# Message phase: deeper rings for the gathered node rows and the normalised results, with a configurable result depth in SlotNorm and a later scatter

A Trainium2 kernel in raw Bass, reviewed for correctness before it was run.

## The reference

~~~python
import numpy as np
import jax
import jax.numpy as jnp
def _softmax(x, axis=-1):
    return jax.nn.softmax(x, axis=axis)
def _gelu(x):
    return jax.nn.gelu(x, approximate=True)
def _silu(x):
    return jax.nn.silu(x)
def _sigmoid(x):
    return jax.nn.sigmoid(x)
def _layernorm(x, axis=-1, eps=1e-05):
    m = jnp.mean(x, axis=axis, keepdims=True)
    v = jnp.var(x, axis=axis, keepdims=True)
    return (x - m) / jnp.sqrt(v + eps)
def _scatter_add(tgt, idx, src, axis=0):
    return tgt.at[idx].add(src)
def _segment_sum(src, seg, n):
    return jax.ops.segment_sum(src, seg, n)
kernel_name = 'mk_gnn_resnorm_d4_gnn_r64_02f18a'
def setup_inputs(seed: int=0):
    np.random.seed(seed)
    _w = jnp.asarray
    def _rec_inputs():
        import jax
        import jax.numpy as jnp
        _gk = jax.random.key(seed)
        x = -0.000202 + 1 * jax.random.normal(jax.random.fold_in(_gk, 1), (100000, 64), jnp.float32)
        src = jax.random.randint(jax.random.fold_in(_gk, 2), (50000,), 0, 100000, jnp.int32)
        dst = jax.random.randint(jax.random.fold_in(_gk, 3), (50000,), 0, 100000, jnp.int32)
        _o = jnp.argsort(dst, stable=True)
        src = src[_o]
        dst = dst[_o]
        edge_attr_32 = 0.000216709 + 1.00012 * jax.random.normal(jax.random.fold_in(_gk, 12), (50000, 32), jnp.float32)
        edge_attr_64 = -6.74381e-05 + 0.999835 * jax.random.normal(jax.random.fold_in(_gk, 13), (50000, 64), jnp.float32)
        edge_type_10 = jax.random.randint(jax.random.fold_in(_gk, 15), (50000,), 0, 10, jnp.int32)
        return (x, src, dst, edge_attr_32, edge_attr_64, edge_type_10)
    x, src, dst, edge_attr_32, edge_attr_64, edge_type_10 = _rec_inputs()
    def _L0_gnn_setup():
        import jax, jax.numpy as jnp
        import numpy as np
        N_NODES = 100000
        def gcn_conv(x, edge_index, W, b):
            src, dst = (edge_index[0], edge_index[1])
            n = x.shape[0]
            deg = jax.ops.segment_sum(jnp.ones(src.shape[0], dtype=x.dtype), dst, num_segments=n) + 1.0
            dinv = jax.lax.rsqrt(deg)
            h = x @ W
            coef = dinv[src] * dinv[dst]
            msg = h[src] * coef[:, None]
            agg = jax.ops.segment_sum(msg, dst, num_segments=n)
            agg = agg + h * (dinv * dinv)[:, None]
            return agg + b
        key = jax.random.key(seed)
        k0, k1, k2, k3 = jax.random.split(key, 4)
        d_in, d_hid, d_out = (64, 128, 64)
        n_edges = 25000
        x = jax.random.normal(k0, (N_NODES, d_in), dtype=jnp.float32)
        edge_index = jax.random.randint(k1, (2, n_edges), 0, N_NODES, dtype=jnp.int32)
        W1 = jax.random.normal(k2, (d_in, d_hid), dtype=jnp.float32) / np.sqrt(d_in)
        b1 = jnp.zeros((d_hid,), dtype=jnp.float32)
        W2 = jax.random.normal(k3, (d_hid, d_out), dtype=jnp.float32) / np.sqrt(d_hid)
        b2 = jnp.zeros((d_out,), dtype=jnp.float32)
        return {'x': x, 'edge_index': edge_index, 'W1': W1, 'b1': b1, 'W2': W2, 'b2': b2}
    _L0_gnn_all = _L0_gnn_setup()
    _L0_gnn_in = {k: v for k, v in _L0_gnn_all.items() if k in ('W1', 'b1', 'W2', 'b2')}
    del _L0_gnn_all
    def _L1_gnn_setup():
        import jax, jax.numpy as jnp
        import numpy as np
        N_NODES = 100000
        N_EDGES = 25000
        IN_FEAT = 64
        OUT_FEAT = 64
        key = jax.random.key(seed)
        ks = jax.random.split(key, 8)
        feature = jax.random.normal(ks[0], (N_NODES, IN_FEAT), dtype=jnp.float32)
        src = jax.random.randint(ks[1], (N_EDGES,), 0, N_NODES, dtype=jnp.int32)
        dst = jax.random.randint(ks[2], (N_EDGES,), 0, N_NODES, dtype=jnp.int32)
        W_out = jax.random.normal(ks[3], (IN_FEAT, OUT_FEAT), dtype=jnp.float32) / np.sqrt(IN_FEAT)
        b_out = jax.random.normal(ks[4], (OUT_FEAT,), dtype=jnp.float32) / np.sqrt(IN_FEAT)
        attn_w = jax.random.normal(ks[5], (2 * OUT_FEAT,), dtype=jnp.float32) / np.sqrt(2 * OUT_FEAT)
        res_W = jax.random.normal(ks[6], (IN_FEAT, OUT_FEAT), dtype=jnp.float32) / np.sqrt(IN_FEAT)
        res_b = jax.random.normal(ks[7], (OUT_FEAT,), dtype=jnp.float32) / np.sqrt(IN_FEAT)
        return {'feature': feature, 'src': src, 'dst': dst, 'W_out': W_out, 'b_out': b_out, 'attn_w': attn_w, 'res_W': res_W, 'res_b': res_b}
    _L1_gnn_all = _L1_gnn_setup()
    _L1_gnn_in = {k: v for k, v in _L1_gnn_all.items() if k in ('W_out', 'b_out', 'attn_w', 'res_W', 'res_b')}
    del _L1_gnn_all
    def _L2_gnn_setup():
        import jax, jax.numpy as jnp
        import numpy as np
        NEG_SLOPE = 0.01
        N_NODES = 100000
        N_EDGES = 1250000
        N_REL = 10
        D = 64
        key = jax.random.key(seed)
        ks = jax.random.split(key, 8)
        return {'nfeat': jax.random.normal(ks[0], (N_NODES, D), dtype=jnp.float32), 'efeat': jax.random.normal(ks[1], (N_EDGES, D), dtype=jnp.float32), 'relation_weight': jax.random.normal(ks[2], (N_REL, D, D), dtype=jnp.float32) * (1.0 / np.sqrt(D)), 'res_fc_w': jax.random.normal(ks[3], (D, D), dtype=jnp.float32) * (1.0 / np.sqrt(D)), 'res_fc2_w': jax.random.normal(ks[4], (D, D), dtype=jnp.float32) * (1.0 / np.sqrt(D)), 'src': jax.random.randint(ks[5], (N_EDGES,), 0, N_NODES, dtype=jnp.int32), 'dst': jnp.sort(jax.random.randint(ks[6], (N_EDGES,), 0, N_NODES, dtype=jnp.int32)), 'etype': jax.random.randint(ks[7], (N_EDGES,), 0, N_REL, dtype=jnp.int32)}
    _L2_gnn_all = _L2_gnn_setup()
    _L2_gnn_in = {k: v for k, v in _L2_gnn_all.items() if k in ('relation_weight', 'res_fc_w', 'res_fc2_w')}
    del _L2_gnn_all
    def _L3_gnn_setup():
        import jax, jax.numpy as jnp
        import numpy as np
        N_NODES = 50000
        N_EDGES = 12500
        D_NODE = 64
        D_EDGE = 32
        D_HID = 128
        def _mlp(x, W1, b1, W2, b2):
            return jax.nn.relu(x @ W1 + b1) @ W2 + b2
        key = jax.random.key(seed)
        ks = jax.random.split(key, 12)
        inp = {'nodes': jax.random.normal(ks[0], (N_NODES, D_NODE), dtype=jnp.float32), 'row': jax.random.randint(ks[1], (N_EDGES,), 0, N_NODES, dtype=jnp.int32), 'col': jax.random.randint(ks[2], (N_EDGES,), 0, N_NODES, dtype=jnp.int32), 'edge_features': jax.random.normal(ks[3], (N_EDGES, D_EDGE), dtype=jnp.float32)}
        d_in_msg = 2 * D_NODE + D_EDGE
        inp['mW1'] = jax.random.normal(ks[4], (d_in_msg, D_HID), dtype=jnp.float32) / np.sqrt(d_in_msg)
        inp['mb1'] = jnp.zeros((D_HID,), dtype=jnp.float32)
        inp['mW2'] = jax.random.normal(ks[5], (D_HID, D_NODE), dtype=jnp.float32) / np.sqrt(D_HID)
        inp['mb2'] = jnp.zeros((D_NODE,), dtype=jnp.float32)
        d_in_upd = 2 * D_NODE
        inp['uW1'] = jax.random.normal(ks[6], (d_in_upd, D_HID), dtype=jnp.float32) / np.sqrt(d_in_upd)
        inp['ub1'] = jnp.zeros((D_HID,), dtype=jnp.float32)
        inp['uW2'] = jax.random.normal(ks[7], (D_HID, D_NODE), dtype=jnp.float32) / np.sqrt(D_HID)
        inp['ub2'] = jnp.zeros((D_NODE,), dtype=jnp.float32)
        return inp
    _L3_gnn_all = _L3_gnn_setup()
    _L3_gnn_in = {k: v for k, v in _L3_gnn_all.items() if k in ('mW1', 'mb1', 'mW2', 'mb2', 'uW1', 'ub1', 'uW2', 'ub2')}
    del _L3_gnn_all
    return {'x': x, 'src': src, 'dst': dst, 'edge_attr_32': edge_attr_32, 'edge_attr_64': edge_attr_64, 'edge_type_10': edge_type_10, 'L0_gnn_W1': _L0_gnn_in['W1'], 'L0_gnn_b1': _L0_gnn_in['b1'], 'L0_gnn_W2': _L0_gnn_in['W2'], 'L0_gnn_b2': _L0_gnn_in['b2'], 'L1_gnn_W_out': _L1_gnn_in['W_out'], 'L1_gnn_b_out': _L1_gnn_in['b_out'], 'L1_gnn_attn_w': _L1_gnn_in['attn_w'], 'L1_gnn_res_W': _L1_gnn_in['res_W'], 'L1_gnn_res_b': _L1_gnn_in['res_b'], 'L2_gnn_relation_weight': _L2_gnn_in['relation_weight'], 'L2_gnn_res_fc_w': _L2_gnn_in['res_fc_w'], 'L2_gnn_res_fc2_w': _L2_gnn_in['res_fc2_w'], 'L3_gnn_mW1': _L3_gnn_in['mW1'], 'L3_gnn_mb1': _L3_gnn_in['mb1'], 'L3_gnn_mW2': _L3_gnn_in['mW2'], 'L3_gnn_mb2': _L3_gnn_in['mb2'], 'L3_gnn_uW1': _L3_gnn_in['uW1'], 'L3_gnn_ub1': _L3_gnn_in['ub1'], 'L3_gnn_uW2': _L3_gnn_in['uW2'], 'L3_gnn_ub2': _L3_gnn_in['ub2']}
def reference(x, src, dst, edge_attr_32, edge_attr_64, edge_type_10, L0_gnn_W1, L0_gnn_b1, L0_gnn_W2, L0_gnn_b2, L1_gnn_W_out, L1_gnn_b_out, L1_gnn_attn_w, L1_gnn_res_W, L1_gnn_res_b, L2_gnn_relation_weight, L2_gnn_res_fc_w, L2_gnn_res_fc2_w, L3_gnn_mW1, L3_gnn_mb1, L3_gnn_mW2, L3_gnn_mb2, L3_gnn_uW1, L3_gnn_ub1, L3_gnn_uW2, L3_gnn_ub2):
    import jax
    import jax.numpy as jnp
    def _L0_gnn_ref(x, edge_index, W1, b1, W2, b2):
        import jax, jax.numpy as jnp
        import numpy as np
        N_NODES = 100000
        def gcn_conv(x, edge_index, W, b):
            src, dst = (edge_index[0], edge_index[1])
            n = x.shape[0]
            deg = jax.ops.segment_sum(jnp.ones(src.shape[0], dtype=x.dtype), dst, num_segments=n) + 1.0
            dinv = jax.lax.rsqrt(deg)
            h = x @ W
            coef = dinv[src] * dinv[dst]
            msg = h[src] * coef[:, None]
            agg = jax.ops.segment_sum(msg, dst, num_segments=n)
            agg = agg + h * (dinv * dinv)[:, None]
            return agg + b
        h = gcn_conv(x, edge_index, W1, b1)
        h = jax.nn.relu(h)
        return gcn_conv(h, edge_index, W2, b2)
    def _L1_gnn_ref(feature, src, dst, W_out, b_out, attn_w, res_W, res_b):
        import jax, jax.numpy as jnp
        import numpy as np
        N_NODES = 100000
        N_EDGES = 25000
        IN_FEAT = 64
        OUT_FEAT = 64
        n = feature.shape[0]
        z = feature @ W_out + b_out
        d = z.shape[1]
        s_src = z @ attn_w[:d]
        s_dst = z @ attn_w[d:]
        e = jax.nn.gelu(s_src[src] + s_dst[dst], approximate=False)
        m = jax.ops.segment_max(e, dst, num_segments=n)
        m = jnp.where(jnp.isfinite(m), m, 0.0)
        ex = jnp.exp(e - m[dst])
        denom = jax.ops.segment_sum(ex, dst, num_segments=n)
        a = ex / jnp.maximum(denom[dst], 1e-20)
        h = jax.ops.segment_sum(a[:, None] * z[src], dst, num_segments=n)
        h = h + (feature @ res_W + res_b)
        return h
    def _L2_gnn_ref(nfeat, efeat, relation_weight, res_fc_w, res_fc2_w, src, dst, etype):
        import jax, jax.numpy as jnp
        import numpy as np
        NEG_SLOPE = 0.01
        N_NODES = 100000
        N_EDGES = 1250000
        N_REL = 10
        D = 64
        n = nfeat.shape[0]
        proj = jnp.einsum('ni,rio->nro', nfeat, relation_weight)
        t_r = proj[src, etype]
        h_r = proj[dst, etype]
        att = jnp.sum(t_r * jnp.tanh(h_r + efeat), axis=-1)
        seg_max = jax.ops.segment_max(att, dst, num_segments=n)
        ex = jnp.exp(att - seg_max[dst])
        seg_sum = jax.ops.segment_sum(ex, dst, num_segments=n)
        a = ex / seg_sum[dst]
        h_nb = jax.ops.segment_sum(nfeat[src] * a[:, None], dst, num_segments=n)
        out = jax.nn.leaky_relu((nfeat + h_nb) @ res_fc_w.T, NEG_SLOPE) + jax.nn.leaky_relu(nfeat * h_nb @ res_fc2_w.T, NEG_SLOPE)
        return out
    def _L3_gnn_ref(nodes, row, col, edge_features, mW1, mb1, mW2, mb2, uW1, ub1, uW2, ub2):
        import jax, jax.numpy as jnp
        import numpy as np
        N_NODES = 50000
        N_EDGES = 12500
        D_NODE = 64
        D_EDGE = 32
        D_HID = 128
        def _mlp(x, W1, b1, W2, b2):
            return jax.nn.relu(x @ W1 + b1) @ W2 + b2
        msg_in = jnp.concatenate([nodes[row], nodes[col], edge_features], axis=-1)
        messages = _mlp(msg_in, mW1, mb1, mW2, mb2)
        aggregated = jax.ops.segment_sum(messages, col, num_segments=nodes.shape[0])
        upd_in = jnp.concatenate([nodes, aggregated], axis=-1)
        return _mlp(upd_in, uW1, ub1, uW2, ub2)
    edge_index = jnp.stack([src, dst])
    x = _layernorm(x + _L0_gnn_ref(x, edge_index, L0_gnn_W1, L0_gnn_b1, L0_gnn_W2, L0_gnn_b2), axis=-1)
    x = _layernorm(x + _L1_gnn_ref(x, src, dst, L1_gnn_W_out, L1_gnn_b_out, L1_gnn_attn_w, L1_gnn_res_W, L1_gnn_res_b), axis=-1)
    x = _layernorm(x + _L2_gnn_ref(x, edge_attr_64, L2_gnn_relation_weight, L2_gnn_res_fc_w, L2_gnn_res_fc2_w, src, dst, edge_type_10), axis=-1)
    x = _layernorm(x + _L3_gnn_ref(x, src, dst, edge_attr_32, L3_gnn_mW1, L3_gnn_mb1, L3_gnn_mW2, L3_gnn_mb2, L3_gnn_uW1, L3_gnn_ub1, L3_gnn_uW2, L3_gnn_ub2), axis=-1)
    return x
_drawn_inputs = setup_inputs
def setup_inputs(seed=0):
    import zlib
    import numpy as np
    out = dict(_drawn_inputs(seed))
    spreads = {'L0_gnn_b1': (0.0, 0.1),
     'L0_gnn_b2': (0.0, 0.1),
     'L3_gnn_mb1': (0.0, 0.373),
     'L3_gnn_mb2': (0.0, 0.1),
     'L3_gnn_ub1': (0.0, 0.1),
     'L3_gnn_ub2': (0.0, 0.1)}
    factors = {}
    for name, (base, spread) in spreads.items():
        noise = np.random.default_rng([zlib.crc32(name.encode()), seed]).standard_normal(out[name].shape)
        drawn = base * np.exp(spread * noise) if base else spread * noise
        out[name] = jnp.asarray(drawn.astype(out[name].dtype))
    for name, factor in factors.items():
        out[name] = (out[name] * factor).astype(out[name].dtype)
    return out
~~~

## The kernel before

This version passed the check below.

Parts that the change does not touch are left out, as marked.

~~~python
from contextlib import ExitStack
import concourse.bass as bass
from concourse import mybir
F32 = mybir.dt.float32
BF16 = mybir.dt.bfloat16
I32 = mybir.dt.int32
F16 = mybir.dt.float16
ALU = mybir.AluOpType
ACT = mybir.ActivationFunctionType
AX_X = mybir.AxisListType.X
P = 128
NODES = 100000
EDGES = 50000
D = 64
HID = 128
DE = 32
RELS = 10
PAIRS = RELS // 2
EPS = 1e-5
SLOPE = 0.01
BLOCKS = 98
ROWS = 8
NODE_BLOCK = P * ROWS
NODE_TAIL = (NODES - (BLOCKS - 1) * NODE_BLOCK) // ROWS
PADDED = BLOCKS * NODE_BLOCK
TILES = 4
EDGE_BLOCK = TILES * P
SLOTS = BLOCKS * EDGE_BLOCK
COLS = BLOCKS * TILES
FULL = EDGES // EDGE_BLOCK
LEFT = EDGES - FULL * EDGE_BLOCK
# ... lines 32 to 34 left out
NOWHERE = 200000
LOW = -1.0e30
CHUNK = 14
NODE_COLS = BLOCKS * ROWS
HALF_COLS = NODE_COLS // 2
HOT = 4
AHEAD = 6
class Signal:
    def __init__(self, ctx, nc, name):
        self.sem = ctx.enter_context(nc.semaphore(name))
# ... lines 45 to 60 left out
class Landing:
    def __init__(self, ctx, nc, name, depth):
        self.sems = [ctx.enter_context(nc.semaphore(f"{name}_{k}")) for k in range(depth)]
# ... lines 64 to 100 left out
GROUP = 7
GROUPS = BLOCKS // GROUP
# ... lines 103 to 111 left out
def build(nc, ctx, ins, out):
    sig = Signals(ctx, nc)
    def sem(name):
        return ctx.enter_context(nc.semaphore(name))
    def sb(c, name, shape, dt=F32):
        return c.enter_context(nc.sbuf_tensor(f"{name}_{sig.phase}", shape, dt))
    def pb(c, name, shape):
        return c.enter_context(nc.psum_tensor(f"{name}_{sig.phase}", shape, F32))
    def dram(name, shape, dt=F32):
        return nc.dram_tensor(name, shape, dt, kind="Internal").ap()
# ... lines 122 to 192 left out
    with ExitStack() as c:
# ... lines 194 to 280 left out
        WEIGHT_LOADS = 36
        ROW_LOADS = 12
        DST_LOADS = 3
# ... lines 284 to 291 left out
        EVEN = FULL // 16 * 16
        with nc.Block() as block:
# ... lines 294 to 313 left out
            def _(dve):
# ... lines 315 to 552 left out
                for wide, at, many, width in ((b2_wide, V_B2, 4, W1), (res_wide, V_RES, ROWS, D), (out_wide, V_OUT, TILES, D),
                                              (ub2_wide, V_UB2, ROWS, D)):
                    vec.tensor_copy(wide[:, :, :], split9[0:3, at:at + width].unsqueeze(1).to_broadcast([3, many, width])).then_inc(*v.one())
                dve.wait_ge(tensor_steps, LONG_MADE)
                vec.tensor_copy(m_w2u[:, :], made_t[0][:, 128:256]).then_inc(*v.one())
# ... lines 558 to 653 left out
            def _(pe):
# ... lines 655 to 672 left out
                pe.wait_ge(vector_steps, made["v1"])
                nc.tensor.matmul(made_t[0][:, 0:D], v1_all[0:D, :], ident[0:D, 0:D], start=True, stop=True).then_inc(tensor_steps, 1)
                pe.wait_ge(weights_in, 16 * WEIGHT_LOADS)
                for k in range(2):
# ... lines 677 to 709 left out
    def real_nodes(table, n):
        return table[n * NODE_BLOCK:min((n + 1) * NODE_BLOCK, NODES), :].rearrange("(p j) d -> p j d", j=ROWS)
    def of_slots(table, b):
        return table[b * EDGE_BLOCK:(b + 1) * EDGE_BLOCK, :].rearrange("(t p) d -> p t d", p=P)
    def cols_of(b):
        return slice(b * TILES, (b + 1) * TILES)
    def over_width(v, parts, rows, width):
        return v.unsqueeze(2).to_broadcast([parts, rows, width])
    class Nodes:
        def __init__(self, c, layer):
            self.layer = layer
            gcn, mlp = layer == "gcn", layer in ("gcn", "update")
# ... lines 722 to 750 left out
            self.inverted, self.ready = sig.get("n_inverted"), sig.get("n_ready")
        def sums(self, n):
            if self.gcn:
                return self.sum_t[n % 2][:, :, 0:4 * W1].rearrange("p g (j d) -> p g j d", d=W1)
# ... lines 755 to 769 left out
        def store(self, sp, n):
            sp.wait_ge(self.ready[n], self.ready.done(n))
            if self.layer == "update":
                sp.dma_start(real_nodes(out, n), self.res[0:real_parts(n), n % 4]).then_inc(self.stored[n], 16)
                return
            to = {"gcn": x1_table, "attention": x2_table, "relations": x3_table}[self.layer]
            sp.dma_start(of_nodes(to, n), self.res[:, n % 4]).then_inc(self.stored[n], 16)
            if self.gcn:
                sp.wait_ge(self.conv_copied[n], self.conv_copied.done(n))
                sp.dma_start(of_nodes(h_table, n), self.conv[:, n % 4]).then_inc(self.conv_stored[n], 16)
        def wait_stored(self, sp):
            for n in range(BLOCKS - 4, BLOCKS):
                sp.wait_ge(self.stored[n], self.stored.done(n))
                if self.gcn:
                    sp.wait_ge(self.conv_stored[n], self.conv_stored.done(n))
# ... lines 785 to 915 left out
        def scale_rows(self, dve, n):
            dve.wait_ge(self.inverted[n], self.inverted.done(n))
            if n >= 4:
                dve.wait_ge(self.stored[n - 4], self.stored.done(n - 4))
            w = self.out_width
            nc.vector.tensor_tensor(self.res[:, n % 4].rearrange("p (g j) d -> p g j d", g=2), self.sums(n),
                                    self.scale[:, n % 2].rearrange("p (g j) -> p g j", g=2).unsqueeze(3).to_broadcast([P, 2, 4, w]),
                                    ALU.mult).then_inc(self.ready[n], 1)
    def own_phase():
        with ExitStack() as c:
# ... lines 926 to 933 left out
            with nc.Block() as block:
                @block.gpsimd
                def _(pool):
                    def gather(n):
                        if n >= 4:
                            pool.wait_ge(scaled_made[n - 4], scaled_made.done(n - 4))
                        if n >= 4:
                            pool.wait_ge(rooted_made[n - 4], rooted_made.done(n - 4))
                        for t in range(TILES):
                            nc.gpsimd.indirect_dma_start(
                                out=rows[:, n % 4, t, :], out_offset=None, in_=x,
                                in_offset=bass.IndirectOffsetOnAxis(ap=dst_idx[:, n * TILES + t:n * TILES + t + 1], axis=0)
                            ).then_inc(gathered[n], 16)
                    over_turns((gather, 0, BLOCKS))
                @block.sync
                def _(sp):
# ... lines 950 to 955 left out
                    def store_own(n):
                        sp.wait_ge(scaled_made[n], scaled_made.done(n))
                        sp.dma_start(of_slots(own_scaled, n), scaled[:, n % 4]).then_inc(scaled_out[n], 16)
                        sp.wait_ge(rooted_made[n], rooted_made.done(n))
                        sp.dma_start(of_slots(own_rooted, n), rooted[:, n % 4]).then_inc(rooted_out[n], 16)
                    sp.wait_ge(slots_set, 1)
                    over_turns((store, AHEAD + 4, BLOCKS), (store_own, AHEAD + 1, BLOCKS), (load, 0, BLOCKS), (store_table, 3, BLOCKS))
# ... lines 963 to 992 left out
                def _(dve):
                    nc.vector.memset(nodes.wide[:, :, :, D + 3:W0], 0.0).then_inc(slots_set, 1)
                    dve.wait_ge(slots_set, 1)
                    def scale_own(n):
                        dve.wait_ge(gathered[n], gathered.done(n))
                        if n >= 4:
                            dve.wait_ge(scaled_out[n - 4], scaled_out.done(n - 4))
# ... lines 1000 to 1037 left out
                    over_turns((sum_up, 1, BLOCKS), (turn, 0, BLOCKS))
                @block.scalar
                def _(act):
                    def copy(n):
                        nodes.copy(act, n)
                    def squares(n):
                        nodes.squares(act, n)
                    def roots(n):
                        nodes.roots(act, n)
                    over_turns((squares, 1, BLOCKS), (roots, 1, BLOCKS), (copy, 0, BLOCKS))
                @block.vector
                def _(dve):
                    def powers(n):
                        nodes.powers(dve, n)
                    def invert(n):
                        nodes.invert(dve, n)
                    def scale_rows(n):
                        nodes.scale_rows(dve, n)
                    over_turns((powers, 1, BLOCKS), (invert, 1, BLOCKS), (scale_rows, 1, BLOCKS))
            sig.end_phase()
    class SlotNorm:
        def __init__(self, c, width=D, eased=False, masked=True, stored=True, sums=2):
            self.width, self.sums = width, sums
            self.sum_t = [pb(c, f"s_sum_t{h}", [P, TILES, width]) for h in range(sums)]
            self.square = sb(c, "s_square", [P, 2, TILES, D])
            self.power = sb(c, "s_power", [P, 2, TILES])
            self.eased = sb(c, "s_eased", [P, 2, TILES])
            self.deviation = sb(c, "s_deviation", [P, 2, TILES])
            self.scale = sb(c, "s_scale", [P, 2, TILES])
            self.masked = sb(c, "s_masked", [P, 2, TILES])
            self.res = sb(c, "s_res", [P, 4, TILES, width])
            self.summed, self.squared = sig.get("s_summed"), sig.get("s_squared")
            self.powered, self.rooted = sig.get("s_powered"), sig.get("s_rooted")
            self.inverted, self.ready = sig.get("s_inverted"), sig.get("s_ready")
            if eased:
                self.eased_made = sig.get("s_eased")
            if masked:
                self.masked_made = sig.get("s_masked")
            if stored:
                self.stored = sig.landing("s_stored")
        def squares(self, act, n):
            act.wait_ge(self.summed[n], self.summed.done(n))
            if n >= 2:
                act.wait_ge(self.powered[n - 2], self.powered.done(n - 2))
            nc.scalar.activation(self.square[:, n % 2], self.sum_t[n % self.sums][:, :, 0:D], ACT.Square, scale=0.125).then_inc(self.squared[n], 1)
        def powers(self, dve, n):
            dve.wait_ge(self.squared[n], self.squared.done(n))
            if n >= 2:
                dve.wait_ge(self.rooted[n - 2], self.rooted.done(n - 2))
            nc.vector.tensor_reduce(self.power[:, n % 2], self.square[:, n % 2], AX_X, ALU.add).then_inc(self.powered[n], 1)
        def ease(self, dve, n, by):
            dve.wait_ge(self.powered[n], self.powered.done(n))
            if n >= 2:
                dve.wait_ge(self.rooted[n - 2], self.rooted.done(n - 2))
            nc.vector.tensor_tensor(self.eased[:, n % 2], self.power[:, n % 2], by, ALU.add).then_inc(self.eased_made[n], 1)
        def roots(self, act, n, eased=False):
            act.wait_ge((self.eased_made if eased else self.powered)[n], (self.eased_made if eased else self.powered).done(n))
            if n >= 2:
                act.wait_ge(self.inverted[n - 2], self.inverted.done(n - 2))
            if eased:
                nc.scalar.activation(self.deviation[:, n % 2], self.eased[:, n % 2], ACT.Sqrt).then_inc(self.rooted[n], 1)
            else:
                nc.scalar.activation(self.deviation[:, n % 2], self.power[:, n % 2], ACT.Sqrt, bias=eps[:, 0:1]).then_inc(self.rooted[n], 1)
        def invert(self, dve, n):
            dve.wait_ge(self.rooted[n], self.rooted.done(n))
            if n >= 2:
                dve.wait_ge(self.ready[n - 2], self.ready.done(n - 2))
            nc.vector.reciprocal(self.scale[:, n % 2], self.deviation[:, n % 2]).then_inc(self.inverted[n], 1)
        def mask(self, dve, n, by):
            dve.wait_ge(self.inverted[n], self.inverted.done(n))
            if n >= 2:
                dve.wait_ge(self.ready[n - 2], self.ready.done(n - 2))
            nc.vector.tensor_tensor(self.masked[:, n % 2], self.scale[:, n % 2], by, ALU.mult).then_inc(self.masked_made[n], 1)
        def scale_rows(self, dve, n, masked=True, stored=None):
            dve.wait_ge((self.masked_made if masked else self.inverted)[n], (self.masked_made if masked else self.inverted).done(n))
            if n >= 4:
                dve.wait_ge((stored or self.stored)[n - 4], (stored or self.stored).done(n - 4))
            by = self.masked if masked else self.scale
            nc.vector.tensor_tensor(self.res[:, n % 4], self.sum_t[n % self.sums][:, :, :], over_width(by[:, n % 2], P, TILES, self.width),
                                    ALU.mult).then_inc(self.ready[n], 1)
        def store(self, sp, n, to):
            sp.wait_ge(self.ready[n], self.ready.done(n))
            sp.dma_start(to, self.res[:, n % 4]).then_inc(self.stored[n], 16)
        def wait_stored(self, sp):
            for n in range(BLOCKS - 4, BLOCKS):
                sp.wait_ge(self.stored[n], self.stored.done(n))
    def slots_of(g):
        return slice(g * GROUP * EDGE_BLOCK, (g + 1) * GROUP * EDGE_BLOCK)
    def place_of(b):
        return slice(b % GROUP * EDGE_BLOCK, (b % GROUP + 1) * EDGE_BLOCK)
    def by_groups(load):
        def at_turn(n):
            if n == 0:
                load(0)
                load(1)
            elif n % GROUP == GROUP - 2 and n >= GROUP and n // GROUP + 1 < GROUPS:
                load(n // GROUP + 1)
        return at_turn
    def flags_of(table, b, parts):
        return table[b * EDGE_BLOCK:(b + 1) * EDGE_BLOCK].partition_broadcast(parts)
    def first_conv_phase():
        with ExitStack() as c:
# ... lines 1140 to 1160 left out
            with nc.Block() as block:
                @block.gpsimd
                def _(pool):
                    def gather(n):
                        if n >= 4:
                            pool.wait_ge(scaled[n - 4], scaled.done(n - 4))
                        if n >= 4:
                            pool.wait_ge(index_kept[n - 4], index_kept.done(n - 4))
                        for t in range(TILES):
                            nc.gpsimd.indirect_dma_start(
                                out=got[:, n % 4, t, :], out_offset=None, in_=node_table,
                                in_offset=bass.IndirectOffsetOnAxis(ap=src_idx[:, n * TILES + t:n * TILES + t + 1], axis=0)
                            ).then_inc(gathered[n], 16)
                    over_turns((gather, 0, BLOCKS))
                @block.sync
                def _(sp):
                    sp.wait_ge(zeros_set, 1)
                    def load(n):
                        if n >= 4:
                            sp.wait_ge(turned[n - 4], turned.done(n - 4))
                        sp.dma_start(rows[:, n % 4, :, D:P], of_slots(own_scaled, n)).then_inc(own_in[n], 16)
                    def load_flags(g):
                        if g >= 2:
# ... lines 1184 to 1188 left out
                    def load_rooted(n):
                        if n >= 4:
                            sp.wait_ge(terms_made[n - 4], terms_made.done(n - 4))
                        sp.dma_start(rooted[:, n % 4], of_slots(own_rooted, n)).then_inc(rooted_in[n], 16)
                    def store(n):
                        sp.wait_ge(conv_made[n], conv_made.done(n))
                        sp.dma_start(of_slots(h_table, n), conv[:, n % 4]).then_inc(conv_out[n], 16)
                        sp.wait_ge(terms_made[n], terms_made.done(n))
                        sp.dma_start(of_slots(own_terms, n), terms[:, n % 4]).then_inc(terms_out[n], 16)
                    def load_nodes(n):
                        nodes.load(sp, n)
# ... lines 1200 to 1208 left out
                def _(pe):
                    def turn(n):
                        pe.wait_ge(own_in[n], own_in.done(n))
                        pe.wait_ge(scaled[n], scaled.done(n))
                        if n >= 2:
# ... lines 1214 to 1257 left out
                def _(dve):
                    nc.vector.memset(same[D:P, :, :], 0.0).then_inc(zeros_set, 1)
                    dve.wait_ge(zeros_set, 1)
                    def scale(n):
                        dve.wait_ge(gathered[n], gathered.done(n))
                        if n >= 4:
                            dve.wait_ge(turned[n - 4], turned.done(n - 4))
# ... lines 1265 to 1299 left out
    def second_conv_phase():
        with ExitStack() as c:
# ... lines 1302 to 1314 left out
            with nc.Block() as block:
                @block.gpsimd
                def _(pool):
                    def gather(n):
                        if n >= 4:
                            pool.wait_ge(turned[n - 4], turned.done(n - 4))
                        for t in range(TILES):
                            col = block_of(n) * TILES + t
                            nc.gpsimd.indirect_dma_start(
                                out=rows[:, n % 4, t, 0:D], out_offset=None, in_=h_table,
                                in_offset=bass.IndirectOffsetOnAxis(ap=slot_idx[:, 0, col:col + 1], axis=0)
                            ).then_inc(gathered[n], 16)
                    over_turns((gather, 0, BLOCKS))
                @block.sync
                def _(sp):
                    def load(n):
                        b = block_of(n)
                        if n >= 4:
                            sp.wait_ge(turned[n - 4], turned.done(n - 4))
                        sp.dma_start(rows[:, n % 4, :, D:P], of_slots(own_terms, b)).then_inc(own_in[n], 16)
                    def load_flags(g):
                        if g >= 2:
# ... lines 1337 to 1352 left out
                def _(pe):
                    def turn(n):
                        pe.wait_ge(gathered[n], gathered.done(n))
                        pe.wait_ge(own_in[n], own_in.done(n))
                        if n >= 1:
                            pe.wait_ge(scanned[n - 1], scanned.done(n - 1))
# ... lines 1359 to 1429 left out
    class Softmax:
        def __init__(self, c, chunk, back, many_shares):
            self.chunk, self.chunks, self.back, self.k = chunk, BLOCKS // chunk, back, int(back)
            n = self.chunks
            V_STEPS = 21 if many_shares else 22
# ... lines 1435 to 1670 left out
    def attention_phase():
        X = CHUNK + 11
        RING, SCANS = X + 4, X + 4
        with ExitStack() as c:
# ... lines 1675 to 1687 left out
            with nc.Block() as block:
                @block.gpsimd
                def _(pool):
                    def gather(n):
                        if n >= RING:
                            pool.wait_ge(weighed[n - RING], weighed.done(n - RING))
                        if n >= RING:
                            pool.wait_ge(score_kept[n - RING], score_kept.done(n - RING))
                        if n >= 4:
                            pool.wait_ge(gathered[n - 4], gathered.done(n - 4))
                        for t in range(TILES):
                            nc.gpsimd.indirect_dma_start(
                                out=got[:, n % RING, t, :], out_offset=None, in_=x1_table,
                                in_offset=bass.IndirectOffsetOnAxis(ap=slot_idx[:, 1, n * TILES + t:n * TILES + t + 1], axis=0)
                            ).then_inc(gathered[n], 16)
                    over_turns((gather, 0, BLOCKS))
                @block.sync
                def _(sp):
                    soft.load_first(sp)
                    sp.wait_ge(cleared, 2)
                    def load(n):
                        if n >= 3:
                            sp.wait_ge(turned[n - 3], turned.done(n - 3))
                        sp.dma_start(rows[:, n % 3, :, D:P], of_slots(x1_table, n)[:, :, 0:D]).then_inc(own_in[n], 16)
                        if n >= 4:
                            sp.wait_ge(scanned[n - 4], scanned.done(n - 4))
# ... lines 1714 to 1727 left out
                def _(pe):
                    def turn(n):
                        if n < BLOCKS:
                            pe.wait_ge(own_in[n], own_in.done(n))
                        if n >= X:
                            if n >= X:
# ... lines 1734 to 1774 left out
                def _(act):
                    def keep_score(n):
                        act.wait_ge(gathered[n], gathered.done(n))
                        if n >= 2 * CHUNK:
                            if n // CHUNK - 2 >= 0:
# ... lines 1780 to 1791 left out
                def _(dve):
# ... lines 1793 to 1795 left out
                    def weigh(b):
                        n = b + X
                        dve.wait_ge(soft.shares_turned[b // CHUNK], soft.shares_turned.done(b // CHUNK))
                        dve.wait_ge(gathered[b], gathered.done(b))
                        if n >= 3:
                            dve.wait_ge(turned[n - 3], turned.done(n - 3))
# ... lines 1802 to 1836 left out
    def relation_phase():
        CH = 7
        X = CH + 8
        RING, SCANS = X + 4, X + 6
        with ExitStack() as c:
# ... lines 1842 to 1875 left out
            with nc.Block() as block:
                @block.gpsimd
                def _(pool):
                    def gather(n):
                        if n >= RING:
                            pool.wait_ge(weighed[n - RING], weighed.done(n - RING))
                        if n >= 4:
                            pool.wait_ge(gathered[n - 4], gathered.done(n - 4))
                        for t in range(TILES):
                            col = block_of(n) * TILES + t
                            nc.gpsimd.indirect_dma_start(
                                out=got[:, n % RING, t, :], out_offset=None, in_=x2_table,
                                in_offset=bass.IndirectOffsetOnAxis(ap=slot_idx[:, 0, col:col + 1], axis=0)
                            ).then_inc(gathered[n], 16)
                    over_turns((gather, 0, BLOCKS))
                @block.sync
                def _(sp):
                    soft.load_first(sp)
                    sp.wait_ge(cleared, 3)
                    def load(n):
                        b = block_of(n)
                        if n >= 3:
                            sp.wait_ge(turned[n - 3], turned.done(n - 3))
                        sp.dma_start(rows[:, n % 3, :, D:P], of_slots(x2_table, b)).then_inc(own_in[n], 16)
                        if n >= 3:
                            sp.wait_ge(scanned[n - 3], scanned.done(n - 3))
                        sp.dma_start(keep[D:P, n % 3, :], flags_of(flags_f[1], b, D)).then_inc(same_in[n], 16)
                    def load_feats(n):
# ... lines 1904 to 1910 left out
                        for k in range(2):
# ... lines 1912 to 1917 left out
                            else:
                                for h in range(2):
                                    sp.dma_start(feats[:, n % 3, 2 * h:2 * h + 2, k, :],
                                                 of_slots(attr, b)[:, 2 * h:2 * h + 2, :]).then_inc(feats_in[n], 16)
                        if n >= 4:
                            sp.wait_ge(picked_made[n - 4], picked_made.done(n - 4))
# ... lines 1924 to 1938 left out
                def _(pe):
                    def turn(n):
                        if n < BLOCKS:
                            pe.wait_ge(own_in[n], own_in.done(n))
                        if n >= X:
                            if n >= X:
# ... lines 1945 to 1950 left out
                    def join(n):
                        pe.wait_ge(gathered[n], gathered.done(n))
                        pe.wait_ge(copied[n], copied.done(n))
                        for t in range(TILES):
# ... lines 1955 to 2042 left out
                def _(dve):
# ... lines 2044 to 2047 left out
                    def weigh(m):
                        n = m + X
                        dve.wait_ge(soft.shares_kept[m // CH], soft.shares_kept.done(m // CH))
                        dve.wait_ge(gathered[m], gathered.done(m))
                        if n >= 3:
                            dve.wait_ge(turned[n - 3], turned.done(n - 3))
# ... lines 2054 to 2107 left out
                                                       op0=ALU.mult, op1=ALU.max).then_inc(leaked[m], 1)
                    def powers(m):
                        norm.powers(dve, m)
                    def invert(m):
                        norm.invert(dve, m)
                    def select(m):
                        norm.mask(dve, m, is_first[:, cols_of(block_of(m))])
                    def scale(m):
                        norm.scale_rows(dve, m)
                    def keep_shares(eng, k):
                        soft.keep_shares(eng, k, weighed, (k - 1) * CH - 1)
                    over_turns((sum_up, 1, BLOCKS + X), (pick_out, 3, BLOCKS), soft.after(6, soft.run_peaks, dve), soft.after(8, soft.copy_fades, dve),
                               soft.after(8, soft.run_totals, dve), soft.after(9, keep_shares, dve), (pair_up, 3, BLOCKS), (mix, X + 2, BLOCKS),
                               (leak, X + 3, BLOCKS), (weigh, X, BLOCKS), (mask, 1, BLOCKS), (powers, X + 4, BLOCKS),
                               soft.after(5, soft.raise_rows, dve), soft.after(6, soft.enter_peaks, dve), soft.after(6, soft.raise_all, dve),
                               soft.after(6, soft.soften, dve), soft.after(7, soft.sum_rows, dve),
                               (invert, X + 4, BLOCKS), (select, X + 4, BLOCKS), (scale, X + 4, BLOCKS),
                               soft.after(8, soft.enter_totals, dve), soft.after(8, soft.sum_all, dve), soft.after(8, soft.share_out, dve))
            sig.end_phase()
    def message_phase():
        with ExitStack() as c:
            norm = SlotNorm(c, masked=False, stored=False)
            rows = sb(c, "m_rows", [P, 4, TILES, P])
            feats = sb(c, "m_feats", [P, 4, TILES, DE])
            feats_s = sb(c, "m_feats_s", [DE, 2, EDGE_BLOCK])
            keep = sb(c, "m_keep", [P, 2, GROUP * EDGE_BLOCK], BF16)
            same = sb(c, "m_same", [P, 2, GROUP * EDGE_BLOCK], BF16)
            count = sb(c, "m_count", [6, 2, GROUP * EDGE_BLOCK], BF16)
            both = sb(c, "m_both", [P, 4, EDGE_BLOCK])
            total = sb(c, "m_total", [P, 2, EDGE_BLOCK])
            hidden = sb(c, "m_hidden", [P, 2, EDGE_BLOCK])
            rows_t = [pb(c, f"m_rows_t{h}", [P, EDGE_BLOCK]) for h in range(2)]
            feats_t = pb(c, "m_feats_t", [DE, EDGE_BLOCK])
            hidden_t = [pb(c, f"m_hidden_t{h}", [P, EDGE_BLOCK]) for h in range(2)]
            new_t = pb(c, "m_new_t", [P, EDGE_BLOCK])
            gathered, scattered = sig.landing("gathered", TILES), sig.landing("scattered", TILES)
            own_in, feats_in = sig.landing("own_in"), sig.landing("feats_in", 2)
            flags_in, count_in = sig.landing("flags_in", 2, 2, GROUPS), sig.landing("root_in", 1, 2, GROUPS)
            turned, feats_turned, scanned = sig.get("turned"), sig.get("feats_turned"), sig.get("scanned")
            feats_copied, projected, bent, summed = sig.get("feats_copied"), sig.get("projected"), sig.get("bent"), sig.get("added")
            renewed, curved = sig.get("renewed"), sig.get("curved")
            zeros_set = sem("m_zeros_set")
            with nc.Block() as block:
                @block.gpsimd
                def _(pool):
                    def gather(n):
                        if n >= 4:
                            pool.wait_ge(turned[n - 4], turned.done(n - 4))
                        for t in range(TILES):
                            nc.gpsimd.indirect_dma_start(
                                out=rows[:, n % 4, t, 0:D], out_offset=None, in_=x3_table,
                                in_offset=bass.IndirectOffsetOnAxis(ap=slot_idx[:, 1, n * TILES + t:n * TILES + t + 1], axis=0)
                            ).then_inc(gathered[n], 16)
                    def scatter(n):
                        pool.wait_ge(norm.ready[n], norm.ready.done(n))
                        for t in range(TILES):
                            nc.gpsimd.indirect_dma_start(
                                out=out, out_offset=bass.IndirectOffsetOnAxis(ap=put_out[:, n * TILES + t:n * TILES + t + 1], axis=0),
                                in_=norm.res[:, n % 4, t, :], in_offset=None, bounds_check=NODES - 1,
                                oob_is_err=False).then_inc(scattered[n], 16)
                    over_turns((gather, 0, BLOCKS), (scatter, 5, BLOCKS))
                    for n in range(BLOCKS - 4, BLOCKS):
                        pool.wait_ge(scattered[n], scattered.done(n))
                @block.sync
                def _(sp):
                    sp.wait_ge(zeros_set, 1)
                    def load(n):
                        if n >= 4:
                            sp.wait_ge(turned[n - 4], turned.done(n - 4))
                        sp.dma_start(rows[:, n % 4, :, D:P], of_slots(x3_table, n)).then_inc(own_in[n], 16)
                        if n >= 4:
                            sp.wait_ge(feats_turned[n - 4], feats_turned.done(n - 4))
                        attr, first = ins["edge_attr_32"], n * EDGE_BLOCK
                        if n == BLOCKS - 1:
                            whole = LEFT // P
                            sp.dma_start(feats[:, n % 4, 0:whole, :],
                                         attr[first:first + whole * P, :].rearrange("(t p) d -> p t d", p=P)).then_inc(feats_in[n], 16)
                            sp.dma_start(feats[0:LEFT - whole * P, n % 4, whole, :], attr[first + whole * P:EDGES, :]).then_inc(feats_in[n], 16)
                        else:
                            for h in range(2):
                                sp.dma_start(feats[:, n % 4, 2 * h:2 * h + 2, :], of_slots(attr, n)[:, 2 * h:2 * h + 2, :]).then_inc(feats_in[n], 16)
                    def load_flags(g):
                        if g >= 2:
                            sp.wait_ge(summed[0], summed.done(g * GROUP - GROUP - 1))
                        sp.dma_start(keep[D:P, g % 2, :], flags_b[0][slots_of(g)].partition_broadcast(D)).then_inc(flags_in[g], 16)
                        sp.dma_start(same[:, g % 2, :], flags_b[0][slots_of(g)].partition_broadcast(P)).then_inc(flags_in[g], 16)
                        if g >= 2:
                            sp.wait_ge(renewed[0], renewed.done(g * GROUP - GROUP - 1))
                        sp.dma_start(count[:, g % 2, :], count6[:, slots_of(g)]).then_inc(count_in[g], 16)
                    over_turns((load, 0, BLOCKS), (by_groups(load_flags), 0, BLOCKS))
                @block.tensor
                def _(pe):
                    def turn_feats(n):
                        pe.wait_ge(feats_in[n], feats_in.done(n))
                        if n >= 1:
                            pe.wait_ge(feats_copied[n - 1], feats_copied.done(n - 1))
                        for t in range(TILES):
                            last = nc.tensor.transpose(feats_t[:, t * P:(t + 1) * P], feats[:, n % 4, t, :], ident[:, :])
                        last.then_inc(feats_turned[n], 1)
                    def turn(n):
                        pe.wait_ge(own_in[n], own_in.done(n))
                        pe.wait_ge(gathered[n], gathered.done(n))
                        if n >= 2:
                            pe.wait_ge(scanned[n - 2], scanned.done(n - 2))
                        for t in range(TILES):
                            last = nc.tensor.transpose(rows_t[n % 2][:, t * P:(t + 1) * P], rows[:, n % 4, t, :], ident[:, :])
                        last.then_inc(turned[n], 1)
                    def project(n):
                        pe.wait_ge(scanned[n], scanned.done(n))
                        pe.wait_ge(feats_copied[n], feats_copied.done(n))
                        if n >= 2:
                            pe.wait_ge(summed[n - 2], summed.done(n - 2))
                        nc.tensor.matmul(hidden_t[n % 2][:, :], m_w1[:, :], both[:, n % 4, :], start=True, stop=False)
                        nc.tensor.matmul(hidden_t[n % 2][:, :], m_w1e[:, :], feats_s[:, n % 2, :], start=False,
                                         stop=True).then_inc(projected[n], 1)
                    def renew(n):
                        pe.wait_ge(count_in[n // GROUP], count_in.done(n // GROUP))
                        if n >= 1:
                            pe.wait_ge(curved[n - 1], curved.done(n - 1))
                        nc.tensor.matmul(new_t[:, :], split9[0:6, V_MB2:V_MB2 + HID], count[:, (n // GROUP) % 2, place_of(n)], start=True, stop=False)
                        nc.tensor.matmul(new_t[:, :], u_w1_low[:, :], both[:, n % 4, :], start=False, stop=False)
                        pe.wait_ge(summed[n], summed.done(n))
                        nc.tensor.matmul(new_t[:, :], m_w2u[:, :], total[:, n % 2, :], start=False, stop=True).then_inc(renewed[n], 1)
                    def add_up(n):
                        pe.wait_ge(curved[n], curved.done(n))
                        if n >= 2:
                            pe.wait_ge(norm.ready[n - 2], norm.ready.done(n - 2))
# ... lines 2235 to 2303 left out
_INS = ["x", "src", "dst", "edge_attr_32", "edge_attr_64", "edge_type_10", "L0_gnn_W1", "L0_gnn_b1", "L0_gnn_W2",
# ... lines 2305 to 2307 left out
def kernel(**inputs):
# ... lines 2309 to 2314 left out
    for name in _INS:
        a = _np.ascontiguousarray(inputs[name])
        arrays[f"in_{name}_dram"] = a
        args[name] = nc.dram_tensor(f"in_{name}_dram", a.shape, _mybir.dt.from_np(a.dtype), kind="ExternalInput").ap()
    out = nc.dram_tensor("out_dram", (NODES, D), F32, kind="ExternalOutput").ap()
# ... lines 2320 to 2323 left out
~~~

## The change

The message phase kept four blocks of gathered rows and four blocks of normalised results, so the gather queue and the scatter queue were tied closely to the tensor and vector engines. The change gives both buffers six slots, adds a `deep` parameter to `SlotNorm` (default four) and moves the scatter from five to seven turns behind the gather. The landing semaphores stay as they are, so each issuing queue first waits for its own transfer of four blocks earlier. The aim is more slack for the indirect DMAs without changing any value.

~~~diff
--- before.py
+++ after.py
@@ -1055,18 +1055,18 @@
                         nodes.scale_rows(dve, n)
                     over_turns((powers, 1, BLOCKS), (invert, 1, BLOCKS), (scale_rows, 1, BLOCKS))
             sig.end_phase()
     class SlotNorm:
-        def __init__(self, c, width=D, eased=False, masked=True, stored=True, sums=2):
-            self.width, self.sums = width, sums
+        def __init__(self, c, width=D, eased=False, masked=True, stored=True, sums=2, deep=4):
+            self.width, self.sums, self.deep = width, sums, deep
             self.sum_t = [pb(c, f"s_sum_t{h}", [P, TILES, width]) for h in range(sums)]
             self.square = sb(c, "s_square", [P, 2, TILES, D])
             self.power = sb(c, "s_power", [P, 2, TILES])
             self.eased = sb(c, "s_eased", [P, 2, TILES])
             self.deviation = sb(c, "s_deviation", [P, 2, TILES])
             self.scale = sb(c, "s_scale", [P, 2, TILES])
             self.masked = sb(c, "s_masked", [P, 2, TILES])
-            self.res = sb(c, "s_res", [P, 4, TILES, width])
+            self.res = sb(c, "s_res", [P, deep, TILES, width])
             self.summed, self.squared = sig.get("s_summed"), sig.get("s_squared")
             self.powered, self.rooted = sig.get("s_powered"), sig.get("s_rooted")
             self.inverted, self.ready = sig.get("s_inverted"), sig.get("s_ready")
             if eased:
@@ -1109,12 +1109,12 @@
                 dve.wait_ge(self.ready[n - 2], self.ready.done(n - 2))
             nc.vector.tensor_tensor(self.masked[:, n % 2], self.scale[:, n % 2], by, ALU.mult).then_inc(self.masked_made[n], 1)
         def scale_rows(self, dve, n, masked=True, stored=None):
             dve.wait_ge((self.masked_made if masked else self.inverted)[n], (self.masked_made if masked else self.inverted).done(n))
-            if n >= 4:
-                dve.wait_ge((stored or self.stored)[n - 4], (stored or self.stored).done(n - 4))
+            if n >= self.deep:
+                dve.wait_ge((stored or self.stored)[n - self.deep], (stored or self.stored).done(n - self.deep))
             by = self.masked if masked else self.scale
-            nc.vector.tensor_tensor(self.res[:, n % 4], self.sum_t[n % self.sums][:, :, :], over_width(by[:, n % 2], P, TILES, self.width),
+            nc.vector.tensor_tensor(self.res[:, n % self.deep], self.sum_t[n % self.sums][:, :, :], over_width(by[:, n % 2], P, TILES, self.width),
                                     ALU.mult).then_inc(self.ready[n], 1)
         def store(self, sp, n, to):
             sp.wait_ge(self.ready[n], self.ready.done(n))
             sp.dma_start(to, self.res[:, n % 4]).then_inc(self.stored[n], 16)
@@ -2125,10 +2125,11 @@
                                soft.after(8, soft.enter_totals, dve), soft.after(8, soft.sum_all, dve), soft.after(8, soft.share_out, dve))
             sig.end_phase()
     def message_phase():
         with ExitStack() as c:
-            norm = SlotNorm(c, masked=False, stored=False)
-            rows = sb(c, "m_rows", [P, 4, TILES, P])
+            RING = 6
+            norm = SlotNorm(c, masked=False, stored=False, deep=RING)
+            rows = sb(c, "m_rows", [P, RING, TILES, P])
             feats = sb(c, "m_feats", [P, 4, TILES, DE])
             feats_s = sb(c, "m_feats_s", [DE, 2, EDGE_BLOCK])
             keep = sb(c, "m_keep", [P, 2, GROUP * EDGE_BLOCK], BF16)
             same = sb(c, "m_same", [P, 2, GROUP * EDGE_BLOCK], BF16)
@@ -2150,32 +2151,38 @@
             with nc.Block() as block:
                 @block.gpsimd
                 def _(pool):
                     def gather(n):
+                        if n >= RING:
+                            pool.wait_ge(turned[n - RING], turned.done(n - RING))
                         if n >= 4:
-                            pool.wait_ge(turned[n - 4], turned.done(n - 4))
+                            pool.wait_ge(gathered[n - 4], gathered.done(n - 4))
                         for t in range(TILES):
                             nc.gpsimd.indirect_dma_start(
-                                out=rows[:, n % 4, t, 0:D], out_offset=None, in_=x3_table,
+                                out=rows[:, n % RING, t, 0:D], out_offset=None, in_=x3_table,
                                 in_offset=bass.IndirectOffsetOnAxis(ap=slot_idx[:, 1, n * TILES + t:n * TILES + t + 1], axis=0)
                             ).then_inc(gathered[n], 16)
                     def scatter(n):
                         pool.wait_ge(norm.ready[n], norm.ready.done(n))
+                        if n >= 4:
+                            pool.wait_ge(scattered[n - 4], scattered.done(n - 4))
                         for t in range(TILES):
                             nc.gpsimd.indirect_dma_start(
                                 out=out, out_offset=bass.IndirectOffsetOnAxis(ap=put_out[:, n * TILES + t:n * TILES + t + 1], axis=0),
-                                in_=norm.res[:, n % 4, t, :], in_offset=None, bounds_check=NODES - 1,
+                                in_=norm.res[:, n % RING, t, :], in_offset=None, bounds_check=NODES - 1,
                                 oob_is_err=False).then_inc(scattered[n], 16)
-                    over_turns((gather, 0, BLOCKS), (scatter, 5, BLOCKS))
+                    over_turns((gather, 0, BLOCKS), (scatter, 7, BLOCKS))
                     for n in range(BLOCKS - 4, BLOCKS):
                         pool.wait_ge(scattered[n], scattered.done(n))
                 @block.sync
                 def _(sp):
                     sp.wait_ge(zeros_set, 1)
                     def load(n):
+                        if n >= RING:
+                            sp.wait_ge(turned[n - RING], turned.done(n - RING))
                         if n >= 4:
-                            sp.wait_ge(turned[n - 4], turned.done(n - 4))
-                        sp.dma_start(rows[:, n % 4, :, D:P], of_slots(x3_table, n)).then_inc(own_in[n], 16)
+                            sp.wait_ge(own_in[n - 4], own_in.done(n - 4))
+                        sp.dma_start(rows[:, n % RING, :, D:P], of_slots(x3_table, n)).then_inc(own_in[n], 16)
                         if n >= 4:
                             sp.wait_ge(feats_turned[n - 4], feats_turned.done(n - 4))
                         attr, first = ins["edge_attr_32"], n * EDGE_BLOCK
                         if n == BLOCKS - 1:
@@ -2209,9 +2216,9 @@
                         pe.wait_ge(gathered[n], gathered.done(n))
                         if n >= 2:
                             pe.wait_ge(scanned[n - 2], scanned.done(n - 2))
                         for t in range(TILES):
-                            last = nc.tensor.transpose(rows_t[n % 2][:, t * P:(t + 1) * P], rows[:, n % 4, t, :], ident[:, :])
+                            last = nc.tensor.transpose(rows_t[n % 2][:, t * P:(t + 1) * P], rows[:, n % RING, t, :], ident[:, :])
                         last.then_inc(turned[n], 1)
                     def project(n):
                         pe.wait_ge(scanned[n], scanned.done(n))
                         pe.wait_ge(feats_copied[n], feats_copied.done(n))
~~~

## The check

The check is the build for the chip, then a run in the instruction-level simulator with its race detector on. The run must end, and the outputs must be finite and agree with the reference within bounds. The ways it can end:

A. it passes
B. a data race: two accesses to the same memory (SBUF, PSUM or DRAM) that nothing orders, a PSUM bank conflict among them
C. a semaphore race: a wait that different increments can meet, or an increment or clear that is not ordered with a wait and can change what the wait sees
D. deadlock or hang: instructions wait on each other for ever, whether the build finds the cycle, the simulator stops, or the run times out
E. NaN or inf turns up in an output or on the way
F. wrong values: finite, but they differ from the reference by more than the check allows
G. a read of memory that was never written or still holds another tile's data, or an access out of bounds
H. the build refuses the kernel: no space, an operand or instruction that the hardware rules do not allow, or a check of the builder such as low-precision accumulation
I. the chip stops the program with an error

## The review, before the run

Depth of the landing semaphores, the riskiest point. The rings are now six deep while `gathered`, `own_in` and `scattered` evidently still cycle through four semaphores, since `wait_stored` and the final scatter loop wait for exactly the last four blocks. Block n and block n-4 therefore share a semaphore, and `turned[n - RING]` alone would let both be in flight on it. Each issuer closes this:
- Pool waits `gathered[n - 4]` before gather n.
- SP waits `own_in[n - 4]` before load n.
- Pool waits `scattered[n - 4]` before scatter n.

So the increments of one semaphore are serialised, and a count of 64 per gathered block (four tiles of 16) or 16 per own load can be met only by the intended block. A reader may find the count already past its target, which is harmless for `wait_ge`. The attention and relation phases use the same form (`gathered[n - 4]` beside a longer `RING`) and passed.

`rows`. The writers are gather n (columns 0:D) and load n (columns D:P), in slot n % 6. Both wait `turned[n - RING]`. The reader is the transpose in `turn`, which uses n % RING and waits both `own_in[n]` and `gathered[n]`. All three indices were changed together. Slots 4 and 5 are first filled whole by blocks 4 and 5, so no unwritten bytes are read.

`norm.res`. DVE writes slot n % `self.deep` after `scattered[n-6]`, given that the elided call passes `stored=scattered`, as `stored=False` requires. Scatter n reads n % RING after `norm.ready[n]`. With `deep=RING` the two indices agree. When DVE waits for scatter n-6, scatter n-2 on the same semaphore cannot have been issued, because Pool itself waits `scattered[n-6]` first. `SlotNorm.store` keeps `n % 4`, but it belongs to phases with the default depth of four; the message phase has no stored landing and scatters instead.

Deadlock.
- `scale_rows(n)` needs scatter n-6, which Pool issues at turn n+1, after gather n+1. That gather needs `turned[n-5]`; before, the same turn needed `turned[n-3]`.
- Gather m now follows scatter m-8 in Pool order, where it followed scatter m-6.
- Every cross-engine wait that the change alters has become weaker. The new waits are on transfers the same queue issued earlier, and those complete on their own. No cycle is added.

Ordering lost by relaxing `turned[n-4]` in `load`. `feats` keeps its own wait on `feats_turned[n - 4]` and its ring of four. At turn n = 7(g-1)+5 the flag reload waits `summed` of block 7g-8, the last block of group g-2. `summed` follows `projected`, which follows `scanned`, so the reads of `keep` and `same` are covered without the old wait. `count` waits `renewed` of the same block.

Space. `rows` grows from 8192 to 12288 bytes per partition and `res` from 4096 to 6144. The buffers of this phase then total about 86 KB, reserving all partitions even for `count`. The Trainium skill's SBUF page gives roughly 208 KiB usable on trn2. Resident weights and indices would have to exceed 120 KB to overflow, which the visible sizes do not suggest.

SWDGE load. At most four blocks of gathers and four of scatters are in flight, the same bounds as before.

DRAM. `out` receives the same scatters from the same indices, later in Pool order, and Pool still waits the last four blocks. `x3_table` is only read here.

PSUM banks, operand shapes, dtypes and arithmetic are unchanged. Other `SlotNorm` users keep `deep=4`, which reproduces the old code.

Least trusted place: the four-semaphore landings under six-slot rings, with the elided DVE part of this phase next. Another user of `rows` or `norm.res` there with `n % 4` would break, but `gather`, `load`, `turn`, `scale_rows` and `scatter` account for the whole data flow.

Chances: A 93%, B 2%, C 2%, D 1%, E 0.3%, F 0.7%, G 0.3%, H 0.5%, I 0.2%.

Forecast: A.

## The result

The version passed the check. It also gave the right result on a Trainium2 chip.

## Which parts matter

Each of these was run through the same check:

- the change without its part at lines 1068 to 1116 (from `self.res = sb(c, "s_res", [P, 4, TILES, width])`) of the kernel before: was refused by the build ("IndexError: index 4 for dimension 1 is out of range [0, 4) for [128, 4, 4, 64]. Note bass does not support negative indexing. /   line 2152, in message_phase: @block.gpsimd /   line 2173, in _: over_turns((gather, 0, BLOCKS), (scatter, 7, BLOCKS))")
- the change without its part at lines 2154 to 2163 (from `if n >= 4:`) of the kernel before: failed with a data race ("RaceCondition: Single-core race (core 0) / READ(m_rows_7) without proper synchronization with prior op WRITE(m_rows_7) that updates gathered_0 to 8144, but this READ only waited on gathered_0 >= 8128. The prior op is SDMA packets on SWDGE queue 0 (qPoolDynamic) engines 0,1,2,3,4,5,6,7,8,9,10,11,12,13,14,15 (#1996 on engine 0). / Prior Instruction I-60343 :  PL DMACopy out=[dt.float32@m_rows_7_set:[[3072, 128], [1, 64]]] in=[dt.float32@x3_table_set:[[64, 150528], [1, 64]], dt.int32@slot_idx_0_set+424:[[784, 128], [1, 1]], R[Pool_last_index_60341]] queue=q")
- the change without its part at lines 2175 to 2213 (from `if n >= 4:`) of the kernel before: failed with a data race ("RaceCondition: Single-core race (core 0) / READ(m_rows_7) without proper synchronization with prior op WRITE(m_rows_7) that updates gathered_2 to 7760, but this READ only waited on gathered_2 >= 7744. The prior op is SDMA packets on SWDGE queue 0 (qPoolDynamic) engines 0,1,2,3,4,5,6,7,8,9,10,11,12,13,14,15 (#1984 on engine 0). / Prior Instruction I-60305 :  PL DMACopy out=[dt.float32@m_rows_7_set:[[3072, 128], [1, 64]]] in=[dt.float32@x3_table_set:[[64, 150528], [1, 64]], dt.int32@slot_idx_0_set+416:[[784, 128], [1, 1]], R[Pool_last_index_60303]] queue=q")

## Why

The version holds because every user of a widened ring moved to the same modulus, and because each wait that the wider ring weakened got a replacement on the shared semaphore. The runs bear out the first point. The second rests on the code alone.

**`rows`: three users, one modulus.** Pool gathers into `rows[:, n % RING, t, 0:D]`, SP loads `rows[:, n % RING, :, D:P]`, and the tensor engine transposes `rows[:, n % RING, t, :]`. Reuse is ordered by `turned[n - RING]` in both writers, and the read by `own_in[n]` and `gathered[n]`. Two runs broke the agreement.

In the second run the gather went back to `n % 4` while load and transpose kept six. The tool names a write with index `slot_idx_0_set+424`. The index plane starts at 392 (98 × 4 columns), so the column is 32, which is block 8, tile 0. With `n % 4` that block goes to slot 0, as the zero offset in `m_rows_7_set` confirms. The gather waited only `turned[4]`. Block 6 reads slot 0, since 6 % 6 = 0.

At that turn the tensor engine's last wait on `gathered_0` was for block 4. Five earlier phases give 25 × 64 × 5 = 8000, and blocks 0 and 4 bring it to 8128, the figure reported. So block 6's transpose raced with block 8's gather.

In the third run load and transpose went back to `n % 4` while the gather kept six. Offset 416 is column 24, block 6, tile 0, in slot 0. The latest transpose that the gather waited for was block 0's (`turned[0]`). Block 4 reads slot 0 under `n % 4`, and its last wait on `gathered_2` was for block 2: 24 × 64 × 5 + 64 = 7744, again as reported.

These counts assume that the semaphores run on across phases. `Landing` is left out, but both figures and both offsets fit.

**`res`: size and index.** The first run left the buffer four deep and `scale_rows` at `n % 4`, with the scatter at `n % RING`. The build refused it with "IndexError: index 4 for dimension 1 is out of range [0, 4)", so allocation and reader have to change together. In the version itself, scatter n waits `norm.ready[n]`, and `scale_rows` waits `self.deep` blocks back. A six-deep buffer with only the writer left at `n % 4` would pass the bounds check yet hand scatter 4 a slot that the phase had not filled; not run.

**Four semaphores under six slots.** With `turned[n - 4]`, gather n could not start before block n-4 had landed, because the transpose had waited for it. `turned[n - RING]` no longer implies this, so blocks n-4 and n could share one semaphore in flight. The Trainium skill's DMA page says that a count can then be reached by the later transfer while the earlier one is incomplete.

The lines `gathered[n - 4]`, `own_in[n - 4]` and `scattered[n - 4]` restore the order. The last is there because `scale_rows(n)` itself now waits for no scatter later than n-6.

**Progress.** `scale_rows(n)` needs scatter n-6. Pool issues it at turn n+1, after a gather that needs `turned[n-5]`, so Pool is not held by the block DVE is scaling. The pass confirms that the phase ends.

**Not settled.** No run removed a same-semaphore wait by itself: the second run took out `gathered[n - 4]` and `scattered[n - 4]` together with the gather's slot index, the third took out `own_in[n - 4]` together with the slot index of load and transpose, and the ring mismatch explains both reports. Keeping the scatter at five turns is not run. The DVE part of the phase, including the `stored` argument of `scale_rows`, is left out.

## On a chip

The version also gave the right result on a Trainium2 chip, so the simulator pass is borne out there. A right result in one run still does not show every completion order of the gathers and scatters; the protection against that is the same-semaphore waits in the code, and no chip run without them is shown.

## The review in hindsight

The forecast was right. The deciding step was to follow each buffer through all its users: "All three indices were changed together" for `rows`, and "With `deep=RING` the two indices agree" for `res`. The three runs with a part left out fail at exactly those agreements.

The other strong step was to see that four semaphores now serve six slots and to find the line in each issuer that closes this. It was named as the least trusted place. The runs neither confirm nor refute it, since none isolates those waits.

One sentence holds only while scatter n-6 is still in flight: "scatter n-2 on the same semaphore cannot have been issued, because Pool itself waits `scattered[n-6]` first." Once scatter n-6 has landed, scatter n-2 may be out by the time DVE reaches its wait. What the Pool wait ensures is that scatter n-6 has landed before that, so the count DVE waits for cannot be made up from the later scatter. The conclusion stands for this weaker reason.

## What to carry to other kernels

When a ring is made deeper, list every allocation, writer and reader of the buffer and check that all use the new modulus; here a half-changed ring gave a data race or an index error each time. Then check separately whether the completion semaphores got deeper too: where they did not, the old reuse wait may have been what kept two transfers off one semaphore, and then something has to replace it, such as a direct wait on the earlier transfer. A race report's index offset and semaphore values can be turned back into block numbers, which shows at once which two trips met.
